# Reworked end of the last batch in the gated FFN: final down-projection order, split output layernorm, tail adds and stores

A Trainium2 kernel in raw Bass, reviewed for correctness before it was run.

## The reference

~~~python
import numpy as np
import jax
import jax.numpy as jnp
def _softmax(x, axis=-1):
    return jax.nn.softmax(x, axis=axis)
def _gelu(x):
    return jax.nn.gelu(x, approximate=True)
def _silu(x):
    return jax.nn.silu(x)
def _sigmoid(x):
    return jax.nn.sigmoid(x)
def _layernorm(x, axis=-1, eps=1e-05):
    m = jnp.mean(x, axis=axis, keepdims=True)
    v = jnp.var(x, axis=axis, keepdims=True)
    return (x - m) / jnp.sqrt(v + eps)
def _scatter_add(tgt, idx, src, axis=0):
    return tgt.at[idx].add(src)
def _segment_sum(src, seg, n):
    return jax.ops.segment_sum(src, seg, n)
kernel_name = 'mk_sandwich_d2_jaxref_r4_b7c72c'
def setup_inputs(seed: int=0):
    np.random.seed(seed)
    _w = jnp.asarray
    def _L0_attn_setup():
        import jax, jax.numpy as jnp
        import numpy as np
        key = jax.random.key(seed)
        B, C, N = (8, 64, 512)
        x = jax.random.normal(key, (B, C, N), dtype=jnp.float32)
        return {'x': x}
    _L0_attn_in = _L0_attn_setup()
    def _L0_ffn_setup():
        import math
        import jax, jax.numpy as jnp
        import numpy as np
        DIM = 512
        RANK = 8
        B, T = (4, 1024)
        def _orthogonal(key, n):
            a = jax.random.normal(key, (n, n), dtype=jnp.float32)
            q, r = jnp.linalg.qr(a)
            q = q * jnp.sign(jnp.diagonal(r))[None, :]
            return q
        key = jax.random.key(seed)
        kx, kf = jax.random.split(key)
        x = jax.random.normal(kx, (B, T, DIM), dtype=jnp.float32)
        fkeys = jax.random.split(kf, RANK)
        factors = jnp.stack([_orthogonal(fkeys[r], DIM) * (r + 1) ** (-0.5) for r in range(RANK)])
        bias = jnp.zeros((DIM,), dtype=jnp.float32)
        return {'x': x, 'factors': factors, 'bias': bias}
    _L0_ffn_in = _L0_ffn_setup()
    def _L1_attn_setup():
        import jax, jax.numpy as jnp
        import numpy as np
        DIMS = 512
        HEAD_DIM = 64
        NUM_HEADS = DIMS // HEAD_DIM
        GQA_HEADS = 2
        EPS = 1e-08
        key = jax.random.key(seed)
        ks = jax.random.split(key, 6)
        b, s = (2, 512)
        kv_dims = HEAD_DIM * GQA_HEADS
        x = jax.random.normal(ks[0], (b, s, DIMS), dtype=jnp.float32)
        Wq = jax.random.normal(ks[1], (DIMS, DIMS), dtype=jnp.float32) * 0.02
        Wk = jax.random.normal(ks[2], (kv_dims, DIMS), dtype=jnp.float32) * 0.02
        Wv = jax.random.normal(ks[3], (kv_dims, DIMS), dtype=jnp.float32) * 0.02
        Wo = jax.random.normal(ks[4], (DIMS, DIMS), dtype=jnp.float32) * 0.02
        norm_scale = jnp.ones((DIMS,), dtype=jnp.float32)
        split_scale = jnp.full((DIMS,), 0.1, dtype=jnp.float32)
        return {'x': x, 'norm_scale': norm_scale, 'split_scale': split_scale, 'Wq': Wq, 'Wk': Wk, 'Wv': Wv, 'Wo': Wo}
    _L1_attn_in = _L1_attn_setup()
    def _L1_ffn_setup():
        import jax, jax.numpy as jnp
        import numpy as np
        HIDDEN = 512
        INTER = 1408
        B, S = (2, 512)
        def _ternary(key, shape):
            return jax.random.randint(key, shape, -1, 2).astype(jnp.float32)
        key = jax.random.key(seed)
        ks = jax.random.split(key, 7)
        x = jax.random.normal(ks[0], (B, S, HIDDEN), dtype=jnp.float32)
        gate_w = _ternary(ks[1], (INTER, HIDDEN))
        up_w = _ternary(ks[2], (INTER, HIDDEN))
        down_w = _ternary(ks[3], (HIDDEN, INTER))
        gate_s = jax.random.uniform(ks[4], (INTER,), minval=0.01, maxval=0.1, dtype=jnp.float32)
        up_s = jax.random.uniform(ks[5], (INTER,), minval=0.01, maxval=0.1, dtype=jnp.float32)
        down_s = jax.random.uniform(ks[6], (HIDDEN,), minval=0.01, maxval=0.1, dtype=jnp.float32)
        return {'x': x, 'gate_w': gate_w, 'up_w': up_w, 'down_w': down_w, 'gate_s': gate_s, 'up_s': up_s, 'down_s': down_s}
    _L1_ffn_in = _L1_ffn_setup()
    _d = {'L0_attn_x': _L0_attn_in['x'], 'L0_ffn_factors': _L0_ffn_in['factors'], 'L0_ffn_bias': _L0_ffn_in['bias'], 'L1_attn_norm_scale': _L1_attn_in['norm_scale'], 'L1_attn_split_scale': _L1_attn_in['split_scale'], 'L1_attn_Wq': _L1_attn_in['Wq'], 'L1_attn_Wk': _L1_attn_in['Wk'], 'L1_attn_Wv': _L1_attn_in['Wv'], 'L1_attn_Wo': _L1_attn_in['Wo'], 'L1_ffn_gate_w': _L1_ffn_in['gate_w'], 'L1_ffn_up_w': _L1_ffn_in['up_w'], 'L1_ffn_down_w': _L1_ffn_in['down_w'], 'L1_ffn_gate_s': _L1_ffn_in['gate_s'], 'L1_ffn_up_s': _L1_ffn_in['up_s'], 'L1_ffn_down_s': _L1_ffn_in['down_s']}
    _x0 = _d['L0_attn_x']
    _d['L0_attn_x'] = jax.random.normal(jax.random.fold_in(jax.random.key(seed), 1), (8, 512, 512), dtype=_x0.dtype)
    del _x0
    return _d
def reference(L0_attn_x, L0_ffn_factors, L0_ffn_bias, L1_attn_norm_scale, L1_attn_split_scale, L1_attn_Wq, L1_attn_Wk, L1_attn_Wv, L1_attn_Wo, L1_ffn_gate_w, L1_ffn_up_w, L1_ffn_down_w, L1_ffn_gate_s, L1_ffn_up_s, L1_ffn_down_s):
    def _L0_attn_ref(x):
        import jax, jax.numpy as jnp
        import numpy as np
        scores = jnp.einsum('bci,bcj->bij', x, x)
        weights = jax.nn.softmax(scores, axis=-1)
        context = jnp.einsum('bij,bcj->bci', weights, x)
        return context
    def _L0_ffn_ref(x, factors, bias):
        import math
        import jax, jax.numpy as jnp
        import numpy as np
        DIM = 512
        RANK = 8
        B, T = (4, 1024)
        def _orthogonal(key, n):
            a = jax.random.normal(key, (n, n), dtype=jnp.float32)
            q, r = jnp.linalg.qr(a)
            q = q * jnp.sign(jnp.diagonal(r))[None, :]
            return q
        rank = factors.shape[0]
        mixed = jnp.einsum('btd,rde->bte', x, factors)
        mixed = mixed / math.sqrt(rank) + bias
        return mixed
    def _L1_attn_ref(x, norm_scale, split_scale, Wq, Wk, Wv, Wo):
        import jax, jax.numpy as jnp
        import numpy as np
        DIMS = 512
        HEAD_DIM = 64
        NUM_HEADS = DIMS // HEAD_DIM
        GQA_HEADS = 2
        EPS = 1e-08
        b, s, d = x.shape
        H, G, dh = (NUM_HEADS, GQA_HEADS, HEAD_DIM)
        hpg = H // G
        nrm = jnp.linalg.norm(x, axis=-1, keepdims=True) * d ** (-0.5)
        h = norm_scale * x / (nrm + EPS) * split_scale
        q = (h @ Wq.T).reshape(b, s, H, dh)
        k = (h @ Wk.T).reshape(b, s, G, dh)
        v = (h @ Wv.T).reshape(b, s, G, dh)
        q = q.transpose(0, 2, 1, 3).reshape(b, G, hpg, s, dh)
        k = k.transpose(0, 2, 1, 3)
        v = v.transpose(0, 2, 1, 3)
        scores = jnp.einsum('bghsd,bgtd->bghst', q, k) / np.float32(np.sqrt(dh))
        attn = jax.nn.softmax(scores, axis=-1)
        out = jnp.einsum('bghst,bgtd->bghsd', attn, v)
        out = out.reshape(b, H, s, dh).transpose(0, 2, 1, 3).reshape(b, s, H * dh)
        return x + out @ Wo.T
    def _L1_ffn_ref(x, gate_w, up_w, down_w, gate_s, up_s, down_s):
        import jax, jax.numpy as jnp
        import numpy as np
        HIDDEN = 512
        INTER = 1408
        B, S = (2, 512)
        def _ternary(key, shape):
            return jax.random.randint(key, shape, -1, 2).astype(jnp.float32)
        b, s, h = x.shape
        xf = x.reshape(b * s, h)
        g = jnp.einsum('th,ih->ti', xf, gate_w) * gate_s
        u = jnp.einsum('th,ih->ti', xf, up_w) * up_s
        hdn = jax.nn.silu(g) * u
        out = jnp.einsum('ti,hi->th', hdn, down_w) * down_s
        return out.reshape(b, s, -1)
    x = L0_attn_x
    x = x + _layernorm(_L0_attn_ref(_layernorm(x, axis=-1)), axis=-1)
    x = x + _layernorm(_L0_ffn_ref(_layernorm(x, axis=-1), L0_ffn_factors, L0_ffn_bias), axis=-1)
    x = x + _layernorm(_L1_attn_ref(_layernorm(x, axis=-1), L1_attn_norm_scale, L1_attn_split_scale, L1_attn_Wq, L1_attn_Wk, L1_attn_Wv, L1_attn_Wo), axis=-1)
    x = x + _layernorm(_L1_ffn_ref(_layernorm(x, axis=-1), L1_ffn_gate_w, L1_ffn_up_w, L1_ffn_down_w, L1_ffn_gate_s, L1_ffn_up_s, L1_ffn_down_s), axis=-1)
    return x
_drawn_inputs = setup_inputs
def setup_inputs(seed=0):
    import zlib
    import numpy as np
    out = dict(_drawn_inputs(seed))
    spreads = {'L0_ffn_bias': (0.0, 0.1),
     'L1_attn_norm_scale': (1.0, 0.6),
     'L1_attn_split_scale': (0.10000000149011612, 0.6)}
    factors = {'L1_attn_Wq': 8.0, 'L1_attn_Wk': 8.0, 'L1_attn_Wv': 8.0, 'L1_attn_Wo': 8.0}
    for name, (base, spread) in spreads.items():
        noise = np.random.default_rng([zlib.crc32(name.encode()), seed]).standard_normal(out[name].shape)
        drawn = base * np.exp(spread * noise) if base else spread * noise
        out[name] = jnp.asarray(drawn.astype(out[name].dtype))
    for name, factor in factors.items():
        out[name] = (out[name] * factor).astype(out[name].dtype)
    return out
~~~

## The kernel before

This version passed the check below.

Parts that the change does not touch are left out, as marked.

~~~python
from contextlib import ExitStack
import concourse.bass as bass
from concourse import mybir
P = 128
B = 8
N = 512
T = N // P
HEADS = 8
GROUPS = 2
DH = 64
HPG = HEADS // GROUPS
INTER = 1408
IT = INTER // P
RANK = 8
EPS = 1e-5
EPS_RMS = 1e-8
F32 = mybir.dt.float32
F32R = mybir.dt.float32r
I32 = mybir.dt.int32
U16 = mybir.dt.uint16
ALU = mybir.AluOpType
ACT = mybir.ActivationFunctionType
AX = mybir.AxisListType.X
# ... lines 24 to 67 left out
class FirstNorm:
    def __init__(self, nc, s, stack, name):
        def sb(what, shape):
            return stack.enter_context(nc.sbuf_tensor(f"{name}_{what}", shape, F32, side="right"))
        def sem(what):
            return s.stack.enter_context(nc.semaphore(f"{name}_{what}"))
# ... lines 74 to 89 left out
def attention_and_map(nc, s, resident, x_in, xt_in, factors, bias, x_out, attention_buffers, following):
    if True:
        def sb(name, shape, dt=F32):
            return resident.enter_context(nc.sbuf_tensor(name, shape, dt))
        def sem(name):
            return s.stack.enter_context(nc.semaphore("a0_" + name))
# ... lines 96 to 135 left out
        score = [s.banks.enter_context(nc.psum_tensor(f"score{i}", [P, N], F32)) for i in range(2)]
        turned = [s.banks.enter_context(nc.psum_tensor(f"turned{i}", [P, N], F32)) for i in range(2)]
        context = [s.banks.enter_context(nc.psum_tensor(f"context{i}", [P, N], F32)) for i in range(T)]
# ... lines 139 to 157 left out
        def map_sem(name):
            return s.stack.enter_context(nc.semaphore("f0_" + name))
# ... lines 160 to 346 left out
        def _(act):
            def hi_of_xn(b, p, t):
# ... lines 349 to 354 left out
                nc.scalar.activation(xh[p][:, t, :], s.x[:, b * T + t, :], ACT.Identity, bias=shift[:, t:t + 1],
                                     scale=rs[:, t:t + 1]).then_inc(xh_ready, 1)
            def copy_upper(b, t):
                act.wait_ge(scored, b * T + t + 1)
# ... lines 359 to 372 left out
            def hi_of_prob(b, p, g):
                act.wait_ge(turn_ready, b * T + g + 1)
                nc.scalar.copy(pth[p][:, :, block_at(g)], blocks_of(turned[g % 2][:, :])).then_inc(hi_ready, 1)
            def norm(b, t):
                act.wait_ge(oscales, b * 2 + t // 2 + 1)
                if b == B - 1 and t >= 4:
                    act.wait_ge(last_added, t - 4 + 1)
                elif b * T + t >= 4:
                    act.wait_ge(added, b * T + t - 4 + 1)
                nc.scalar.activation(normed[:, t % 4, :], context[t][:, :], ACT.Identity,
                                     bias=oshift[:, t:t + 1], scale=ors[:, t:t + 1]).then_inc(ctx_normed, 1)
            def map_xn(b, p, tiles):
                if tiles[0] == 0:
# ... lines 386 to 390 left out
                for t in tiles:
                    nc.scalar.activation(m_xn[p][:, t, :], s.x[:, b * T + t, :], ACT.Identity,
                                         bias=m_shift[:, t:t + 1], scale=m_rs[:, t:t + 1]).then_inc(m_xn_ready, 1)
            def map_hi(b, p, t):
                act.wait_ge(m_turn_ready, b * T + t + 1)
# ... lines 396 to 400 left out
            def map_norm(b, t):
                if t == 0:
                    act.wait_ge(m_oscales, b + 1)
                if b == 0:
                    act.wait_ge(last_added, t + 1)
                else:
                    act.wait_ge(m_added, (b - 1) * T + t + 1)
                nc.scalar.activation(normed[:, t, :], mixed[:, t, :], ACT.Identity,
                                     bias=m_oshift[:, t:t + 1], scale=m_ors[:, t:t + 1]).then_inc(m_normed, 1)
            for t in range(T):
                hi_of_xn(0, 0, t)
# ... lines 412 to 477 left out
            def query_weights_hi(k):
# ... lines 479 to 481 left out
                nc.scalar.activation(g.wqh[:, k, :], s.prob[:, k, :], ACT.Identity,
                                     scale=s.feature[:, 3, k:k + 1]).then_inc(g.wq_hi, 1)
            def key_value_weights_hi(k):
                if k == 0:
# ... lines 486 to 504 left out
        def _(dve):
# ... lines 506 to 549 left out
            def output_stats(b, t):
                dve.wait_ge(ctx_ready, b * T + t + 1)
                tile = nc.vector.bn_stats(obn[:, t, :], context[t][:, :])
                if t % 2 == 1:
                    h = t // 2
                    tile.then_inc(own_obn, 1)
                    dve.wait_ge(own_obn, b * 2 + h + 1)
                    if b > 0:
                        dve.wait_ge(oscales, b * 2 + h - 1)
                    for t in (2 * h, 2 * h + 1):
                        last = nc.vector.bn_aggr(omv[:, t, :], obn[:, t, :])
                    last.then_inc(ostats, 1)
            def map_tile_stats(b, t):
                if b == 0 and t == 0:
# ... lines 564 to 582 left out
            def mixed_of(b, t):
# ... lines 584 to 588 left out
                nc.vector.scalar_tensor_tensor(out=mixed[:, t, :], in0=mix[t][:, :], scalar=RANK ** -0.5,
                                               in1=bias_rows[:, :], op0=ALU.mult, op1=ALU.add).then_inc(mixed_ready, 1)
            def map_tile_output_stats(b, t):
                dve.wait_ge(mixed_ready, b * T + t + 1)
# ... lines 593 to 608 left out
            def body(b, p, first, last):
# ... lines 610 to 671 left out
                if last:
                    lo_of_prob(b, p, 2)
                    lo_of_prob(b, p, 3)
            def add_last(t):
                dve.wait_ge(ctx_normed, (B - 1) * T + t + 1)
                x = s.x[:, (B - 1) * T + t, :]
                nc.vector.tensor_tensor(x, x, normed[:, t % 4, :], ALU.add).then_inc(last_added, 1)
            written_out(body)
            output_stats(B - 2, 3)
# ... lines 681 to 692 left out
            def attention_features():
                dve.wait_ge(s.w_loaded, 6 * 16)
                nc.vector.tensor_tensor(s.feature[:, 2, :], s.feature[:, 0, :], s.feature[:, 1, :],
                                        ALU.mult).then_inc(g.features_ready, 1)
                dve.wait_ge(g.features_ready, 1)
                nc.vector.tensor_scalar(s.feature[:, 3, :], s.feature[:, 2, :], DH ** -0.5, None,
                                        ALU.mult).then_inc(g.features_ready, 1)
            def query_weights_lo(k):
                if k == 0:
# ... lines 702 to 852 left out
def prepare(nc, s):
    s.identity = s.stack.enter_context(nc.sbuf_tensor("identity", [P, P], F32))
    s.minus_half = s.stack.enter_context(nc.sbuf_tensor("minus_half", [P, T], F32))
    s.minus_one = s.stack.enter_context(nc.sbuf_tensor("minus_one", [P, T], F32))
    s.eps_rms = s.stack.enter_context(nc.sbuf_tensor("eps_rms", [P, T], F32))
    s.waits_passed = s.stack.enter_context(nc.semaphore("waits_passed"))
    zeroed = s.stack.enter_context(nc.semaphore("identity_zeroed"))
# ... lines 860 to 869 left out
HALF = (slice(0, DH), slice(DH, P))
UNITS = HEADS * T
TURN_LAG = 4
OUT_LAG = 9
SUM_LAG = OUT_LAG + 2
NAMES = ["v", "q1", "q2", "q3", "h0", "h1", "wo0", "wo1", "h2", "h3", "wo2", "k", "wo3", "q0", "vt"]
SPLIT = [name for name in NAMES if name[0] != "w"]
OWN = ("v", "q1", "q2", "q3")
IN_LAST = OWN + ("h0", "h1", "h2", "h3")
FIRST_SCALES = (0, 1)
STATS = (17, 18, 21, 22)
SCALES = (31, 0)
H = (5, 6, 8, 11)
CONVERT = (25, 26, 32, 39)
SHARE, SHARE_AT_END, SHARE_BESIDE_OUT = 8, 7, 3
LAST_MAP = (0, 1, 2, 3)
PIECES = 3 * IT
MAP_PIECES, LAST_MAP_PIECES = (0, 0, 2, 2, 0, 0, 0, 2), 2
STEP_PIECES = [(20, 26, 28, 30)] * 4 + [(20, 28, 30)] * 3
BY_MAP = sum(MAP_PIECES) + LAST_MAP_PIECES
assert BY_MAP + sum(len(steps) for steps in STEP_PIECES) == PIECES
LOW_COLUMN, LOW_COUNT = 1, 4
HIGH_WEIGHTS = (12, 13, 15, 17, 21, 24)
LOW_WEIGHTS = (14, 16, 18, 20, 22, 25)
INNER_FROM = 26
TILES_AHEAD = 2
assert max(LOW_WEIGHTS) < INNER_FROM
OUTPUT_WEIGHTS = (14, 16, 18, 20)
# ... lines 898 to 923 left out
SHARES, END = side_schedule()
AHEAD = len(SPLIT) - len(OWN)
WO = [END[f"wo{t}"] for t in range(T)]
RESIDUAL = [at - 1 for at in WO]
NORM = [WO[1] + 4, WO[1] + 5, WO[3] + 4, WO[3] + 5]
ADD = [at + 1 for at in NORM]
LAG = {"vt": 1}
BEHIND_EXP = {"h0": 1, "vt": 0}
FREED_FIRST, LOW_SOON = "wo1", "h2"
# ... lines 933 to 971 left out
def attention_fetch(nc, s, stack, norm_scale, split_scale, wq_t, wk_t, wv_t, wo_t, x_in):
    def sb(name, shape):
        return stack.enter_context(nc.sbuf_tensor("g_" + name, shape, F32, side="right"))
# ... lines 975 to 979 left out
    s.piece_loaded = [s.stack.enter_context(nc.semaphore(f"f1_piece_loaded{i}")) for i in range(T + 2)]
    s.piece_read, s.lo_step, s.lo_turned = [
        s.stack.enter_context(nc.semaphore("f1_" + name)) for name in ("piece_read", "lo_step", "lo_turned")]
    s.w_loaded = s.stack.enter_context(nc.semaphore("a1_w_loaded"))
    s.x_first_loaded = s.stack.enter_context(nc.semaphore("a1_x_first_loaded"))
# ... lines 985 to 994 left out
def attention_tensors(nc, s, stack):
    def sb(name, shape, dt=F32):
        return stack.enter_context(nc.sbuf_tensor("g_" + name, shape, dt))
    g = Shared()
    KV = GROUPS * DH
# ... lines 1000 to 1022 left out
    def sem(name):
        return s.stack.enter_context(nc.semaphore("a1_" + name))
# ... lines 1025 to 1028 left out
def grouped_attention(nc, s, x_in, x_out, gated, norm_in):
    if True:
        def sem(name):
            return s.stack.enter_context(nc.semaphore("a1_" + name))
# ... lines 1033 to 1067 left out
        def _(sp):
            def store(b):
                if isinstance(b, int) and b == B - 1:
                    sp.wait_ge(last_added, T)
                else:
                    sp.wait_ge(added, (b + 2) * T)
# ... lines 1074 to 1143 left out
        def _(pool):
# ... lines 1145 to 1147 left out
            def scales_of(b, p, part):
                at = b * 6
                if part == 0:
# ... lines 1151 to 1157 left out
                    nc.gpsimd.tensor_copy(var[:, 1, :], mv[:, :, 1])
                    nc.gpsimd.tensor_scalar(shift[:, :], mv[:, :, 0], -1.0, None, ALU.mult).then_inc(pool_step, 1)
                    pool.wait_ge(pool_step, at + 1)
                    nc.gpsimd.tensor_tensor(power[:, :, :], var[:, :, :], exponents[:, :, :],
# ... lines 1162 to 1166 left out
                elif part == 1:
                    nc.gpsimd.tensor_tensor(rms[:, :], power[:, 1, :], power[:, 0, :], ALU.mult).then_inc(pool_step, 1)
                    pool.wait_ge(pool_step, at + 3)
                    nc.gpsimd.tensor_tensor(rms[:, :], rms[:, :], s.eps_rms[:, :], ALU.add).then_inc(pool_step, 1)
# ... lines 1171 to 1173 left out
                    pool.wait_ge(pool_step, at + 5)
                    nc.gpsimd.tensor_tensor(hs[:, :], power[:, 0, :], inv_rms[:, :], ALU.mult).then_inc(pool_step, 1)
                    nc.gpsimd.tensor_tensor(hshift[:, :], shift[:, :], inv_rms[:, :],
                                            ALU.mult).then_inc(scales, 1)
            def keep_scales(b, p):
                if b > 1:
# ... lines 1180 to 1183 left out
            def normalise(g, u):
                wait_alone(pool, s, inv_ready, g + 1)
                at = u % 4
                nc.gpsimd.tensor_scalar(prob[:, at, :], prob[:, at, :], inv_sum[:, at:at + 1],
                                        1.0, ALU.mult, ALU.mult).then_inc(prob_ready, 1)
            def lo_of_output(b, m):
                pool.wait_ge(oh_ready, b * T + m + 1)
# ... lines 1191 to 1194 left out
            def residual(b, p, t):
# ... lines 1196 to 1199 left out
                nc.gpsimd.tensor_scalar(xn[:, t % 2, :], res[:, t, :], kept[:, p, 0, t:t + 1], 1.0,
                                        ALU.mult, ALU.mult).then_inc(xn_ready, 1)
            def output_scales(b, i):
                half = slice(2 * i, 2 * i + 2)
                pool.wait_ge(ostats, 2 * b + i + 1)
                row_scales(nc, s, pool, omv[:, half, :], ove[:, half], ors[:, half], oshift[:, half],
                           s.minus_half[:, half], opool, b * 4 + i * 2).then_inc(oscales, 1)
            def add(b, t):
                pool.wait_ge(normed_ready, b * T + t + 1)
# ... lines 1209 to 1271 left out
        def _(act):
            def h_of(b, p, t):
# ... lines 1274 to 1280 left out
                nc.scalar.activation(h[:, t % 2, :], x[:, p, t, :], ACT.Identity, bias=offset[:, t:t + 1],
                                     scale=factor[:, t:t + 1]).then_inc(h_ready, 1)
            def hi_of(b, p, name):
                act.wait_ge(side_ready, side_use(b, name) + 1)
# ... lines 1285 to 1301 left out
            def exp(g, u, first):
# ... lines 1303 to 1306 left out
                nc.scalar.activation(prob[:, at, :], score[u % 2][:, :], ACT.Exp, bias=neg_max[:, at:at + 1],
                                     scale=1.0, accum_out=row_sum[:, at:at + 1]).then_inc(exp_ready, 1)
            def v_lo_of(head, hd):
                act.wait_ge(out_ready, head + 1)
                nc.scalar.copy(v_lo_part[:, hd % 2, :], output[HALF[1], :]).then_inc(part_ready, 1)
            def output_weights_hi(k):
                if k == 0:
                    act.wait_ge(rest.mix_ready, B * T)
                nc.scalar.copy(woh[:, k, :], total[:, k, :]).then_inc(own.wo_hi, 1)
            def norm(b, t):
                if t % 2 == 0:
                    act.wait_ge(oscales, 2 * b + t // 2 + 1)
                nc.scalar.activation(total[:, t, :], total[:, t, :], ACT.Identity,
                                     bias=oshift[:, t:t + 1], scale=ors[:, t:t + 1]).then_inc(normed_ready, 1)
            gated.act_counts(act)
            act.wait_ge(x_loaded[0], 16)
# ... lines 1323 to 1396 left out
        def _(dve):
            def stats_of(b, p, t):
# ... lines 1399 to 1406 left out
                if t == T - 1:
# ... lines 1408 to 1413 left out
                    last.then_inc(stats, 1)
            def lo_of(b, p, name, part=None):
                dve.wait_ge(side_hi, side_split(b, name))
                if name == "vt":
# ... lines 1418 to 1447 left out
            def total_stats(b, use, t):
                dve.wait_ge(side_free, use + 1)
                nc.vector.bn_stats(obn[:, t, :], total[:, t, :]).then_inc(total_ready, 1)
                if t % 2 == 1:
                    dve.wait_ge(total_ready, b * T + t + 1 + 2)
                    for t in (t - 1, t):
                        last = nc.vector.bn_aggr(omv[:, t, :], obn[:, t, :])
                    last.then_inc(ostats, 1)
            def sum_of(b, hd):
                dve.wait_ge(part_ready, b * HEADS + hd + 1)
# ... lines 1458 to 1473 left out
            def low_count():
                dve.wait_ge(s.lo_turned, 16)
                nc.vector.reduce_max(s.lo_most, lo_row, AX).then_inc(s.lo_step, 1)
                dve.wait_ge(s.lo_step, 2)
                nc.vector.tensor_scalar(s.lo_counts, s.lo_most, 0.0, None, ALU.is_gt).then_inc(s.lo_step, 1)
            dve.sem_inc(total_ready, 2)
            gated.dve_counts(dve)
# ... lines 1481 to 1501 left out
            def step(b, p, u, first, last, drain):
# ... lines 1503 to 1523 left out
                if not (first and turn_u < 0) and not (drain and turn_u >= 0):
# ... lines 1525 to 1527 left out
                    nc.vector.tensor_tensor(ptl[:, at, :, cols], blocks_of(turned[(g - TURN_LAG) % 3][:, :]),
                                            pth[:, at, :, cols].bitcast(F32), ALU.subtract).then_inc(lo_ready, 1)
                if END[LOW_SOON] + 1 == u and side_runs(LOW_SOON, first, last, drain):
                    lo_of(b, p, LOW_SOON)
# ... lines 1532 to 1556 left out
            written_out(body)
            def add_last(t):
                dve.wait_ge(normed_ready, (B - 1) * T + t + 1)
                nc.vector.tensor_tensor(res[:, t, :], res[:, t, :], total[:, t, :], ALU.add).then_inc(last_added, 1)
            def last_total(t):
                total_of(B - 1, side_use(B, f"wo{t}"), t)
# ... lines 1563 to 1588 left out
        def _(pe):
# ... lines 1590 to 1654 left out
            pe.wait_ge(rest.lo_ready, B * T)
            def step(b, p, u, first, last, drain, between=None):
                g = b * UNITS + u
                turn_u = u - TURN_LAG
# ... lines 1659 to 1749 left out
INNER_PAIRS = IT + T // 2
# ... lines 1751 to 1756 left out
class Gated:
    def __init__(self, nc, s, stack, weights, gate_s, up_s, down_s, x_in, out, norm_in):
# ... lines 1759 to 1761 left out
        def sem(name):
            return s.stack.enter_context(nc.semaphore("f1_" + name))
# ... lines 1764 to 1793 left out
    def tensors(self, nc, stack, prefix, kind):
        def sb(name, shape, dt=F32):
            return stack.enter_context(nc.sbuf_tensor(prefix + name, shape, dt))
# ... lines 1797 to 1824 left out
    def load_weights(self, sp, i):
        if i >= 4:
            sp.wait_ge(self.wh_ready, parts_done(i - 4))
        for j, src in enumerate(self.weights):
            sp.dma_start(self.raw[i][:, 1, j, :], src[i, :, :]).then_inc(self.raw_loaded[i % 4], 16)
    def load_scales(self, sp):
        gate_s, up_s, down_s = self.scale_in
        for dst, src in ((self.inner_scale[:, 0, :], gate_s), (self.inner_scale[:, 1, :], up_s),
                         (self.down_scale[:, :], down_s.partition_broadcast(P))):
            sp.dma_start(dst, src).then_inc(self.scale_loaded, 16)
    def sync_rest(self, sp):
        def body(b, p, last):
            sp.wait_ge(self.added, (b + 1) * T)
            sp.dma_start(rows_of(self.out, b - 1), self.x[:, 1 - p, :, :]).then_inc(self.stored, 16)
            if not last:
                sp.wait_ge(self.stored, b * 16)
                self.load_x(sp, b + 1, 1 - p)
        self.later_batches(sp, body)
        for t in (0, 2, 1, 3):
            sp.wait_ge(*((self.last_added, t + 1) if t < 2 else (self.last_shifted, t - 1)))
            sp.dma_start(self.out[B - 1, t * P:(t + 1) * P, :], self.x[:, (B - 1) % 2, t, :]).then_inc(self.stored, 16)
        sp.wait_ge(self.stored, (B - 1 + T) * 16)
    def pool_counts(self, pool):
        pool.sem_inc(self.added, T)
        pool.sem_inc(self.pool_step, 2)
        pool.sem_inc(self.scales, 1)
    def lo_of_hidden(self, pool, b, p, i):
        at = (i + p) % 2
        pool.wait_ge(self.hh_ready, b * IT + i + 1)
        self.nc.gpsimd.tensor_tensor(self.hl[:, at, :], self.hidden[:, at, :], self.hh[:, at, :].bitcast(F32),
                                     ALU.subtract).then_inc(self.hl_ready, 1)
    def scales_of(self, pool, b):
        pool.wait_ge(self.xn_ready, b * T)
        wait_alone(pool, self.s, self.stats, b + 1)
        row_scales(self.nc, self.s, pool, self.mv, self.ve[:, :], self.rs[:, :], self.shift[:, :],
                   self.s.minus_half[:, :], self.pool_step, b * 2).then_inc(self.scales, 1)
    def output_scales(self, pool, b):
        wait_alone(pool, self.s, self.ostats, b + 1)
        row_scales(self.nc, self.s, pool, self.omv, self.ove[:, :], self.ors[:, :], self.oshift[:, :],
                   self.s.minus_half[:, :], self.opool, b * 2).then_inc(self.oscales, 1)
    def add(self, pool, b, p, t):
        pool.wait_ge(self.normed, b * T + t + 1)
        x = self.x[:, p, t, :]
        self.nc.gpsimd.tensor_tensor(x, x, self.y[:, t, :], ALU.add).then_inc(self.added, 1)
    def pool_rest(self, pool):
        for i in range(2, IT):
            self.lo_of_hidden(pool, 0, 0, i)
            if i == 9:
                self.scales_of(pool, 1)
        def body(b, p, last):
            for i in range(IT):
                if i == 1:
                    self.output_scales(pool, b - 1)
                if 2 <= i < 2 + T:
                    self.add(pool, b - 1, 1 - p, i - 2)
                if i == 9 and not last:
                    self.scales_of(pool, b + 1)
                self.lo_of_hidden(pool, b, p, i)
        self.later_batches(pool, body)
        self.output_scales(pool, B - 1)
    def act_counts(self, act):
        act.sem_inc(self.xn_ready, T)
        act.sem_inc(self.th_ready, T)
    def high_part(self, act, i, j):
        if j == 0:
            act.wait_ge(self.raw_loaded[i % 4], (i // 4 + 1) * 48)
        self.nc.scalar.copy(self.w[i][:, 0, j, :], self.raw[i][:, 1, j, :]).then_inc(self.wh_ready, 1)
    def high_tile(self, act, i):
        act.wait_ge(self.raw_loaded[i % 4], (i // 4 + 1) * 48)
        self.nc.scalar.copy(self.w[i][:, 0, :, :], self.raw[i][:, 1, :, :]).then_inc(self.wh_ready, 1)
    def silu_of(self, act, b, p, i, first):
        act.wait_ge(self.gate_ready, b * IT + i + 1)
        if not (first and i < 2):
            act.wait_ge(self.hidden_ready, b * IT + i - 1)
        self.nc.scalar.activation(self.silu[:, (i + p) % 2, :], self.inner[pair_at(p, i)][:, :], ACT.Silu,
                                  scale=self.inner_scale[:, 0, i:i + 1]).then_inc(self.silu_ready, 1)
    def normalised(self, act, b, p):
        act.wait_ge(self.scales, b + 1)
        act.wait_ge(self.turn_ready, b * T)
        for t in range(T):
            self.nc.scalar.activation(self.xn[t], self.x[:, p, t, :], ACT.Identity, bias=self.shift[:, t:t + 1],
                                      scale=self.rs[:, t:t + 1]).then_inc(self.xn_ready, 1)
    def hi_of_xt(self, act, b, p, t):
        if t == 0:
            act.wait_ge(self.up_ready, b * IT)
        act.wait_ge(self.turn_ready, b * T + t + 1)
        self.nc.scalar.copy(self.xth[:, :, t * P:(t + 1) * P],
                            blocks_of(self.inner[turn_bank(p, t)][:, :])).then_inc(self.th_ready, 1)
    def norm(self, act, b, t):
        if t == 0:
            act.wait_ge(self.oscales, b + 1)
        self.nc.scalar.activation(self.y[:, t, :], self.y[:, t, :], ACT.Identity, bias=self.oshift[:, t:t + 1],
                                  scale=self.ors[:, t:t + 1]).then_inc(self.normed, 1)
    def act_rest(self, act):
        for i in range(4, IT):
            if i + 2 < IT:
                self.high_tile(act, i + 2)
            self.silu_of(act, 0, 0, i, True)
        self.normalised(act, 1, 1)
        for t in range(T):
            self.hi_of_xt(act, 1, 1, t)
        def body(b, p, last):
            for i in range(IT):
                self.silu_of(act, b, p, i, False)
                if 2 <= i < 2 + T:
                    self.norm(act, b - 1, i - 2)
            if not last:
                self.normalised(act, b + 1, 1 - p)
                for t in range(T):
                    self.hi_of_xt(act, b + 1, 1 - p, t)
        self.later_batches(act, body)
        for t in (0, 1):
            self.norm(act, B - 1, t)
        for n, t in enumerate((2, 3)):
            act.wait_ge(self.scaled_sum, n + 1)
            last_x = self.x[:, (B - 1) % 2, t, :]
            self.nc.scalar.activation(last_x, last_x, ACT.Identity, bias=self.oshift[:, t:t + 1],
                                      scale=1.0).then_inc(self.last_shifted, 1)
    def dve_counts(self, dve):
        dve.sem_inc(self.own_bn, 1)
        dve.sem_inc(self.stats, 1)
        dve.sem_inc(self.tl_ready, T)
    def low_part(self, dve, i, j):
        dve.wait_ge(self.wh_ready, 3 * i + j + 1)
        self.nc.vector.tensor_tensor(self.w[i][:, 1, j, :], self.raw[i][:, 1, j, :], self.w[i][:, 0, j, :].bitcast(F32),
                                     ALU.subtract).then_inc(self.wl_ready, 1)
    def low_tile(self, dve, i):
        dve.wait_ge(self.wh_ready, parts_done(i))
        self.nc.vector.tensor_tensor(self.w[i][:, 1, :, :], self.raw[i][:, 1, :, :], self.w[i][:, 0, :, :].bitcast(F32),
                                     ALU.subtract).then_inc(self.wl_ready, 1)
    def hidden_of(self, dve, b, p, i, first):
        dve.wait_ge(self.up_ready, b * IT + i + 1)
        dve.wait_ge(self.silu_ready, b * IT + i + 1)
        if not (first and i < 2):
            dve.wait_ge(self.hl_ready, b * IT + i - 1)
        at = (i + p) % 2
        self.nc.vector.scalar_tensor_tensor(out=self.hidden[:, at, :], in0=self.inner[pair_at(p, i) + 1][:, :],
                                            scalar=self.inner_scale[:, 1, i:i + 1], in1=self.silu[:, at, :],
                                            op0=ALU.mult, op1=ALU.mult).then_inc(self.hidden_ready, 1)
    def hi_of_hidden(self, dve, b, p, i, first):
        at = (i + p) % 2
        if not (first and i < 2):
            dve.wait_ge(self.down_used, b * IT + i - 1)
        dve.wait_ge(self.hidden_ready, b * IT + i + 1)
        self.nc.vector.tensor_copy(self.hh[:, at, :], self.hidden[:, at, :]).then_inc(self.hh_ready, 1)
    def stats_of(self, dve, b, p):
        dve.wait_ge(self.x_loaded[p], (b - p) * 8 + 16)
# ... lines 1972 to 1980 left out
    def lo_of_xt(self, dve, b, p, t):
        dve.wait_ge(self.th_ready, b * T + t + 1)
        cols = slice(t * P, (t + 1) * P)
        self.nc.vector.tensor_tensor(self.xtl[:, :, cols], blocks_of(self.inner[turn_bank(p, t)][:, :]),
                                     self.xth[:, :, cols].bitcast(F32), ALU.subtract).then_inc(self.tl_ready, 1)
    def y_of(self, dve, b, t, last=False):
        if last:
            dve.wait_ge(self.last_down, t + 1)
        else:
            dve.wait_ge(self.down_used, (b + 1) * IT)
        dve.wait_ge(self.added, b * T + t + 1)
        self.nc.vector.tensor_tensor(self.y[:, t, :], self.down[t][:, :], self.down_scale[:, :],
                                     ALU.mult).then_inc(self.y_ready, 1)
    def tile_output_stats(self, dve, b, t):
        dve.wait_ge(self.y_ready, b * T + t + 1)
        return self.nc.vector.bn_stats(self.obn[:, t, :], self.y[:, t, :])
    def output_stats(self, dve, b):
        for t in range(T):
            last = self.tile_output_stats(dve, b, t)
        last.then_inc(self.own_obn, 1)
        wait_alone(dve, self.s, self.own_obn, b + 1)
        for t in range(T):
            last = self.nc.vector.bn_aggr(self.omv[:, t, :], self.obn[:, t, :])
        last.then_inc(self.ostats, 1)
    def dve_rest(self, dve):
        for i in range(4, IT):
# ... lines 2007 to 2010 left out
                self.stats_of(dve, 1, 1)
        for t in range(T):
            self.lo_of_xt(dve, 1, 1, t)
        def body(b, p, last):
            for i in range(IT):
                if i == 0:
                    for t in range(T):
                        self.y_of(dve, b - 1, t)
                self.hidden_of(dve, b, p, i, False)
                self.hi_of_hidden(dve, b, p, i, False)
                if i == 0:
                    self.output_stats(dve, b - 1)
                if i == 8 and not last:
                    self.stats_of(dve, b + 1, 1 - p)
            if not last:
                for t in range(T):
                    self.lo_of_xt(dve, b + 1, 1 - p, t)
        self.later_batches(dve, body)
        for t in range(T):
            self.y_of(dve, B - 1, t, True)
            if t > 0:
                self.tile_output_stats(dve, B - 1, t - 1)
        self.tile_output_stats(dve, B - 1, T - 1).then_inc(self.own_obn, 1)
        dve.wait_ge(self.own_obn, B)
        for t in range(T):
            last = self.nc.vector.bn_aggr(self.omv[:, t, :], self.obn[:, t, :])
        last.then_inc(self.ostats, 1)
        dve.wait_ge(self.oscales, B)
        for t in (2, 3):
            last_x = self.x[:, (B - 1) % 2, t, :]
            self.nc.vector.scalar_tensor_tensor(out=last_x, in0=self.y[:, t, :], scalar=self.ors[:, t:t + 1],
                                                in1=last_x, op0=ALU.mult, op1=ALU.add).then_inc(self.scaled_sum, 1)
        for t in (0, 1):
            dve.wait_ge(self.normed, (B - 1) * T + t + 1)
            last_x = self.x[:, (B - 1) % 2, t, :]
            self.nc.vector.tensor_tensor(last_x, last_x, self.y[:, t, :], ALU.add).then_inc(self.last_added, 1)
    def pe_counts(self, pe):
        pe.sem_inc(self.turn_ready, T)
    def turn(self, pe, b, p, t):
        pe.wait_ge(self.xn_ready, b * T + t + 1)
        pe.wait_ge(self.hidden_ready, b * IT - 1 + t // 2)
        for k in range(T):
            cols = slice(k * P, (k + 1) * P)
            last = self.nc.tensor.transpose(self.inner[turn_bank(p, t)][:, cols], self.xn[t][:, cols],
                                            self.s.identity[:, :])
        last.then_inc(self.turn_ready, 1)
    def inner_part(self, pe, p, i, j, blocks, with_lo):
        w = self.w[i]
        for k in blocks:
            cols = slice(k * P, (k + 1) * P)
            pairs = [(w[:, 0, j, cols], self.xth[:, k, :]), (w[:, 0, j, cols], self.xtl[:, k, :])]
            if with_lo:
                pairs.append((w[:, 1, j, cols], self.xth[:, k, :]))
            for n, (lhsT, rhs) in enumerate(pairs):
                last = self.nc.tensor.matmul(self.inner[pair_at(p, i) + j][:, :], lhsT, rhs,
                                             start=(k == 0 and n == 0), stop=(k == T - 1 and n == len(pairs) - 1))
        if k == T - 1:
            last.then_inc((self.gate_ready, self.up_ready)[j], 1)
    def weights_of(self, pe, i, with_lo):
        pe.wait_ge(self.wl_ready if with_lo else self.wh_ready, parts_done(i))
    def inner_of(self, pe, b, p, i, with_lo):
        if i == 0:
            pe.wait_ge(self.tl_ready, (b + 1) * T)
        if i >= 2:
            pe.wait_ge(self.hidden_ready, b * IT + i - 1)
        for j in range(2):
            self.inner_part(pe, p, i, j, range(T), with_lo)
    def down_of(self, pe, b, p, i, with_lo, bank_free=None, last_of_all=False):
        pe.wait_ge(self.hl_ready, b * IT + i + 1)
        if i == 0 and bank_free is None:
            pe.wait_ge(self.y_ready, b * T)
        at = (i + p) % 2
        for t in range(T):
            if bank_free is not None:
                pe.wait_ge(*bank_free[t])
            cols = slice(t * P, (t + 1) * P)
            hh, hl, wh, wl = self.hh[:, at, cols], self.hl[:, at, cols], self.w[i][:, 0, 2, :], self.w[i][:, 1, 2, :]
            halves = ((hh, wh), (hl, wh), (hh, wl)) if with_lo else ((hh, wh), (hl, wh))
            for n, (l, r) in enumerate(halves):
                last = self.nc.tensor.matmul(self.down[t][:, :], l, r, start=(i == 0 and n == 0),
                                             stop=(i == IT - 1 and n == len(halves) - 1))
            if last_of_all:
                last.then_inc(self.last_down, 1)
        if not last_of_all:
            last.then_inc(self.down_used, 1)
    def pe_rest(self, pe, with_lo):
        for i in range(4, IT):
            self.weights_of(pe, i, with_lo)
            self.inner_of(pe, 0, 0, i, with_lo)
            self.down_of(pe, 0, 0, i - 2, with_lo)
        self.down_of(pe, 0, 0, IT - 2, with_lo)
        for t in range(T):
            self.turn(pe, 1, 1, t)
        self.down_of(pe, 0, 0, IT - 1, with_lo)
        def body(b, p, last):
            for i in range(IT):
                self.inner_of(pe, b, p, i, with_lo)
                if last and i == IT - 1:
                    self.down_of(pe, b, p, i - 2, with_lo)
                if i > 0 and not (last and i == IT - 2):
                    self.down_of(pe, b, p, i - 1, with_lo)
            if not last:
                for t in range(T):
                    self.turn(pe, b + 1, 1 - p, t)
            self.down_of(pe, b, p, IT - 1, with_lo, last_of_all=last)
        self.later_batches(pe, body)
def four_blocks(nc, x_in, xt_in, factors, bias, norm_scale, split_scale, wq_t, wk_t, wv_t, wo_t,
                gate_t, up_t, down_t, gate_s, up_s, down_s, out):
    x_mixed = nc.dram_tensor("x_mixed", [B, N, N], F32).ap()
    x_attended = nc.dram_tensor("x_attended", [B, N, N], F32).ap()
    with ExitStack() as stack:
        s = Shared()
        s.stack = stack
        prepare(nc, s)
        attention_norm = FirstNorm(nc, s, stack, "a1_norm")
        ffn_norm = FirstNorm(nc, s, stack, "f1_norm")
        with ExitStack() as tensors, ExitStack() as started, ExitStack() as banks, nc.Block() as s.block:
            s.banks = banks
            def attention_buffers():
                s.gated_weights = (gate_t, up_t, down_t)
                spare = attention_norm.shift
                s.lo_column, s.lo_most, s.lo_counts = spare[:, 0:1], spare[0:1, 1:2], spare[0:1, 2:3].bitcast(I32)
                s.rms = attention_norm.rs
                s.x_pair = stack.enter_context(nc.sbuf_tensor("x_pair", [P, 2, T, N], F32, side="right"))
# ... lines 2135 to 2143 left out
def kernel(L0_attn_x, L0_ffn_factors, L0_ffn_bias, L1_attn_norm_scale, L1_attn_split_scale,
# ... lines 2145 to 2163 left out
    args = [nc.dram_tensor(name, a.shape, F32, kind="ExternalInput").ap() for name, a in arrays.items()]
    out = nc.dram_tensor("out", (B, N, N), F32, kind="ExternalOutput")
# ... lines 2166 to 2169 left out
~~~

## The change

The end of the last batch is shortened so that its layernorm begins before the whole down-projection is finished. The tensor engine takes the last two inner tiles together, one output row tile at a time, and uses the high half of the hidden values before the low half is ready. Statistics and scales are then computed for row tiles 0–1 and 2–3 separately. The final normalise-and-add work is divided between the scalar and vector engines, and each tile is stored as it completes.

~~~diff
--- before.py
+++ after.py
@@ -1839,10 +1839,10 @@
             if not last:
                 sp.wait_ge(self.stored, b * 16)
                 self.load_x(sp, b + 1, 1 - p)
         self.later_batches(sp, body)
-        for t in (0, 2, 1, 3):
-            sp.wait_ge(*((self.last_added, t + 1) if t < 2 else (self.last_shifted, t - 1)))
+        for t in (0, 1, 3, 2):
+            sp.wait_ge(*((self.last_shifted, 1) if t == 2 else (self.last_added, (1, 2, None, 3)[t])))
             sp.dma_start(self.out[B - 1, t * P:(t + 1) * P, :], self.x[:, (B - 1) % 2, t, :]).then_inc(self.stored, 16)
         sp.wait_ge(self.stored, (B - 1 + T) * 16)
     def pool_counts(self, pool):
         pool.sem_inc(self.added, T)
@@ -1880,9 +1880,13 @@
                 if i == 9 and not last:
                     self.scales_of(pool, b + 1)
                 self.lo_of_hidden(pool, b, p, i)
         self.later_batches(pool, body)
-        self.output_scales(pool, B - 1)
+        for half in range(2):
+            at = slice(2 * half, 2 * half + 2)
+            pool.wait_ge(self.ostats, B + half)
+            row_scales(self.nc, self.s, pool, self.omv[:, at, :], self.ove[:, at], self.ors[:, at], self.oshift[:, at],
+                       self.s.minus_half[:, at], self.opool, (B - 1 + half) * 2).then_inc(self.oscales, 1)
     def act_counts(self, act):
         act.sem_inc(self.xn_ready, T)
         act.sem_inc(self.th_ready, T)
     def high_part(self, act, i, j):
@@ -1932,15 +1936,16 @@
                 self.normalised(act, b + 1, 1 - p)
                 for t in range(T):
                     self.hi_of_xt(act, b + 1, 1 - p, t)
         self.later_batches(act, body)
-        for t in (0, 1):
-            self.norm(act, B - 1, t)
-        for n, t in enumerate((2, 3)):
-            act.wait_ge(self.scaled_sum, n + 1)
-            last_x = self.x[:, (B - 1) % 2, t, :]
-            self.nc.scalar.activation(last_x, last_x, ACT.Identity, bias=self.oshift[:, t:t + 1],
-                                      scale=1.0).then_inc(self.last_shifted, 1)
+        self.norm(act, B - 1, 0)
+        self.norm(act, B - 1, 1)
+        act.wait_ge(self.oscales, B + 1)
+        self.norm(act, B - 1, 3)
+        act.wait_ge(self.scaled_sum, 1)
+        last_x = self.x[:, (B - 1) % 2, 2, :]
+        self.nc.scalar.activation(last_x, last_x, ACT.Identity, bias=self.oshift[:, 2:3],
+                                  scale=1.0).then_inc(self.last_shifted, 1)
     def dve_counts(self, dve):
         dve.sem_inc(self.own_bn, 1)
         dve.sem_inc(self.stats, 1)
         dve.sem_inc(self.tl_ready, T)
@@ -2025,26 +2030,28 @@
             if not last:
                 for t in range(T):
                     self.lo_of_xt(dve, b + 1, 1 - p, t)
         self.later_batches(dve, body)
-        for t in range(T):
-            self.y_of(dve, B - 1, t, True)
-            if t > 0:
-                self.tile_output_stats(dve, B - 1, t - 1)
-        self.tile_output_stats(dve, B - 1, T - 1).then_inc(self.own_obn, 1)
-        dve.wait_ge(self.own_obn, B)
-        for t in range(T):
-            last = self.nc.vector.bn_aggr(self.omv[:, t, :], self.obn[:, t, :])
-        last.then_inc(self.ostats, 1)
-        dve.wait_ge(self.oscales, B)
-        for t in (2, 3):
-            last_x = self.x[:, (B - 1) % 2, t, :]
-            self.nc.vector.scalar_tensor_tensor(out=last_x, in0=self.y[:, t, :], scalar=self.ors[:, t:t + 1],
-                                                in1=last_x, op0=ALU.mult, op1=ALU.add).then_inc(self.scaled_sum, 1)
-        for t in (0, 1):
-            dve.wait_ge(self.normed, (B - 1) * T + t + 1)
+        for half in range(2):
+            self.y_of(dve, B - 1, 2 * half, True)
+            self.y_of(dve, B - 1, 2 * half + 1, True)
+            self.tile_output_stats(dve, B - 1, 2 * half)
+            self.tile_output_stats(dve, B - 1, 2 * half + 1).then_inc(self.own_obn, 1)
+            dve.wait_ge(self.own_obn, B + half)
+            for t in (2 * half, 2 * half + 1):
+                last = self.nc.vector.bn_aggr(self.omv[:, t, :], self.obn[:, t, :])
+            last.then_inc(self.ostats, 1)
+        def add_last(t):
+            dve.wait_ge(self.normed, (B - 1) * T + (0, 1, None, 2)[t] + 1)
             last_x = self.x[:, (B - 1) % 2, t, :]
             self.nc.vector.tensor_tensor(last_x, last_x, self.y[:, t, :], ALU.add).then_inc(self.last_added, 1)
+        add_last(0)
+        add_last(1)
+        dve.wait_ge(self.oscales, B + 1)
+        last_x = self.x[:, (B - 1) % 2, 2, :]
+        self.nc.vector.scalar_tensor_tensor(out=last_x, in0=self.y[:, 2, :], scalar=self.ors[:, 2:3],
+                                            in1=last_x, op0=ALU.mult, op1=ALU.add).then_inc(self.scaled_sum, 1)
+        add_last(3)
     def pe_counts(self, pe):
         pe.sem_inc(self.turn_ready, T)
     def turn(self, pe, b, p, t):
         pe.wait_ge(self.xn_ready, b * T + t + 1)
@@ -2074,9 +2081,9 @@
         if i >= 2:
             pe.wait_ge(self.hidden_ready, b * IT + i - 1)
         for j in range(2):
             self.inner_part(pe, p, i, j, range(T), with_lo)
-    def down_of(self, pe, b, p, i, with_lo, bank_free=None, last_of_all=False):
+    def down_of(self, pe, b, p, i, with_lo, bank_free=None):
         pe.wait_ge(self.hl_ready, b * IT + i + 1)
         if i == 0 and bank_free is None:
             pe.wait_ge(self.y_ready, b * T)
         at = (i + p) % 2
@@ -2088,12 +2095,24 @@
             halves = ((hh, wh), (hl, wh), (hh, wl)) if with_lo else ((hh, wh), (hl, wh))
             for n, (l, r) in enumerate(halves):
                 last = self.nc.tensor.matmul(self.down[t][:, :], l, r, start=(i == 0 and n == 0),
                                              stop=(i == IT - 1 and n == len(halves) - 1))
-            if last_of_all:
-                last.then_inc(self.last_down, 1)
-        if not last_of_all:
-            last.then_inc(self.down_used, 1)
+        last.then_inc(self.down_used, 1)
+    def last_two_downs(self, pe, b, p, with_lo):
+        for t in range(T):
+            cols = slice(t * P, (t + 1) * P)
+            for i in (IT - 2, IT - 1):
+                at = (i + p) % 2
+                hh, hl, wh, wl = self.hh[:, at, cols], self.hl[:, at, cols], self.w[i][:, 0, 2, :], self.w[i][:, 1, 2, :]
+                if t == 0:
+                    pe.wait_ge(self.hh_ready, b * IT + i + 1)
+                self.nc.tensor.matmul(self.down[t][:, :], hh, wh, start=False, stop=False)
+                if with_lo:
+                    self.nc.tensor.matmul(self.down[t][:, :], hh, wl, start=False, stop=False)
+                if t == 0:
+                    pe.wait_ge(self.hl_ready, b * IT + i + 1)
+                last = self.nc.tensor.matmul(self.down[t][:, :], hl, wh, start=False, stop=(i == IT - 1))
+            last.then_inc(self.last_down, 1)
     def pe_rest(self, pe, with_lo):
         for i in range(4, IT):
             self.weights_of(pe, i, with_lo)
             self.inner_of(pe, 0, 0, i, with_lo)
@@ -2106,14 +2125,16 @@
             for i in range(IT):
                 self.inner_of(pe, b, p, i, with_lo)
                 if last and i == IT - 1:
                     self.down_of(pe, b, p, i - 2, with_lo)
-                if i > 0 and not (last and i == IT - 2):
+                if i > 0 and not (last and i >= IT - 2):
                     self.down_of(pe, b, p, i - 1, with_lo)
-            if not last:
+            if last:
+                self.last_two_downs(pe, b, p, with_lo)
+            else:
                 for t in range(T):
                     self.turn(pe, b + 1, 1 - p, t)
-            self.down_of(pe, b, p, IT - 1, with_lo, last_of_all=last)
+                self.down_of(pe, b, p, IT - 1, with_lo)
         self.later_batches(pe, body)
 def four_blocks(nc, x_in, xt_in, factors, bias, norm_scale, split_scale, wq_t, wk_t, wv_t, wo_t,
                 gate_t, up_t, down_t, gate_s, up_s, down_s, out):
     x_mixed = nc.dram_tensor("x_mixed", [B, N, N], F32).ap()
~~~

## The check

The check is the build for the chip, then a run in the instruction-level simulator with its race detector on. The run must end, and the outputs must be finite and agree with the reference within bounds. The ways it can end:

A. it passes
B. a data race: two accesses to the same memory (SBUF, PSUM or DRAM) that nothing orders, a PSUM bank conflict among them
C. a semaphore race: a wait that different increments can meet, or an increment or clear that is not ordered with a wait and can change what the wait sees
D. deadlock or hang: instructions wait on each other for ever, whether the build finds the cycle, the simulator stops, or the run times out
E. NaN or inf turns up in an output or on the way
F. wrong values: finite, but they differ from the reference by more than the check allows
G. a read of memory that was never written or still holds another tile's data, or an access out of bounds
H. the build refuses the kernel: no space, an operand or instruction that the hardware rules do not allow, or a check of the builder such as low-precision accumulation
I. the chip stops the program with an error

## The review, before the run

The numbers used are B=8, T=4, IT=11, with last batch b=7 and p=1.

**PE order and accumulation.** In the last body, `not (last and i >= IT - 2)` drops the ordinary call at i=9 and i=10. The branch for `i == IT - 1` still issues `down_of` for 8, and 7 was issued at i=8. `last_two_downs` then adds 9 and 10, so each inner tile is accumulated exactly once into each `down[t]`. `start=False` is right because tile 0 opened the group. `stop` falls on the `hl·wh` product of i=10, the last matmul into that bank. Both `with_lo` variants issue the same products as before.

**hh/hl slots.** Slot `(i+p)%2` is 0 for i=9 and 1 for i=10, so both tiles are live in separate slots.
- `hi_of_hidden(10)` waits `down_used >= 77+9 = 86`, which `down_of(8)` reaches.
- The last batch now gives nine `down_used` increments, and no visible wait needs more. `y_of` for the last batch waits on `last_down` instead.
- PE reads `hh` after `hh_ready >= 87` and 88, and `hl` after `hl_ready >= 87` and 88. These are the formulas that Pool and the old `down_of` use.
- The waits stand only at t==0, but PE is in order and nothing rewrites the slots afterwards.

**Deadlock on the way in.** `hidden_of(10)` needs `up_ready` 88 (from `inner_of(10)`, already issued), `silu_ready` 88 and `hl_ready` 86. None of these depends on `last_two_downs`.

**PSUM.** `last.then_inc(self.last_down, 1)` runs once per t, giving 1 to 4. `y_of` waits for t+1 before it reads `down[t]`, while PE is already in another bank.

**Statistics semaphores.** Seven increments precede the tail on each of `own_obn`, `ostats` and `oscales`.
- The halves raise `own_obn` to 8 and 9, matching `B + half`.
- `ostats` goes to 8 and 9, matching the Pool waits.
- `oscales` goes to 8 and 9. `norm(act, 7, 0)` waits 8; ACT before tile 3 and DVE before tile 2 wait 9.
- `y_ready` is 29 and 30 before the first pair of `bn_stats`, then 31 and 32.

**`row_scales` base.** The attention block calls it per half with `b * 4 + i * 2`, so one call uses two steps. Here the bases are 14 and 16, and earlier batches leave `opool` at 14. These are consistent.

**Half against half.** While Pool works on `omv[:, 0:2]`, DVE writes `omv[:, 2:4]` and `obn[:, 2:4]`, which are disjoint. Pool writes `ors` and `oshift` columns 2–3 while ACT reads columns 0–1, also disjoint. Reuse from batch 6 is ordered by `added` in `y_of`, which follows `normed`, `oscales` and `ostats`. The replacement of `wait_alone` by `pool.wait_ge` matches the attention block's own `output_scales`.

**Tail.** `normed` stands at 28. ACT does tiles 0, 1, 3, giving 29, 30, 31, and `(0, 1, None, 2)[t]` waits for those values. ACT issues `norm(3)` before it waits on `scaled_sum`. DVE issues the tile 2 product before it waits for `normed` 31. There is no cycle.

In-place `y[:, 0]`, `y[:, 1]` and `y[:, 3]` are rewritten only after their `bn_stats`, through `own_obn`, `ostats` and `oscales`. Tile 2 keeps the old chain: DVE multiply and add, then the ACT shift.

**Stores.** `last_added` is 1, 2, 3 for tiles 0, 1, 3, and SP waits for 1, 2, 3. Tile 2 waits `last_shifted` 1. Four stores keep the final count at `(B - 1 + T) * 16`.

**Numerics and build.** Only the summation order and the path of tile 3 change, and the formulas are equal. Slices such as `self.omv[:, at, :]` have the form already used in the attention block. The one visible caller that passed `last_of_all` has been changed.

**Least trusted place.** The early use of `hh` in `last_two_downs` with its new PE wait on `hh_ready` deserves the least trust, followed by the unseen body of `row_scales`. The counts close in both.

Chances: A 92%, B 2.5%, C 1%, D 1.5%, E 0.5%, F 1%, G 0.5%, H 0.7%, I 0.3%.

Forecast: A

## The result

The version passed the check. It also gave the right result on a Trainium2 chip.

## Which parts matter

Each of these was run through the same check:

- the change without its part at lines 1936 to 1942 (from `for t in (0, 1):`) of the kernel before: deadlocked ("DeadlockException: Deadlock detected! / simulate(): machine quiescent with 7 timeline(s) still parked — deadlock: /   core 0 I-10787: parked on SemWait { wait: SyncWait { sync_type: semaphore, id: 217, ant_name: Some("f1_normed"), wait_mode: sem_ge_imm, wait_value: Some(31), wait_reg: None }, receive_overhead_ns: 7 }")
- the change without its part at lines 2029 to 2047 (from `for t in range(T):`) of the kernel before: deadlocked ("DeadlockException: Deadlock detected! / simulate(): machine quiescent with 11 timeline(s) still parked — deadlock: /   core 0 I-18506: parked on DeviceAcquire { device: Engine { engine: Pool, component: WAIT_STAGE }, role: OTHER, parts: DeviceParts { mask: 65535, mode: 0 } }")

## Why

The version passed the check and gave the right result on a Trainium2 chip. The counts below start from the visible code, with B=8, T=4, IT=11 and last batch b=7.

**ACT and DVE at the tail.** Seven earlier batches leave `normed` at 28. ACT raises it for tiles 0, 1 and 3, so it reaches 29, 30 and 31. DVE waits for those values through `(0, 1, None, 2)[t] + 1`. The product for tile 2 stands before `add_last(3)` on DVE, and `norm(act, B - 1, 3)` stands before the `scaled_sum` wait on ACT, so neither engine waits for something behind its own wait.

The first left-out run decides this place. Old ACT runs norms 0 and 1, waits for `scaled_sum` 1, shifts tile 2, then waits for `scaled_sum` 2. New DVE does `add_last(0)`, `add_last(1)`, the tile 2 product (`scaled_sum` 1), then `add_last(3)`. `normed` stops at 30, and the tool printed `f1_normed` with wait_value 31, the wait in `add_last(3)`. By the code, ACT is stuck at `scaled_sum` 2. Each wait lacks an increment that the mixture no longer contains.

**Two halves of statistics.** `own_obn`, `ostats` and `oscales` each enter the tail at 7. New DVE raises `own_obn` and `ostats` to 8 and 9, and Pool waits on `B + half`, then raises `oscales` to 8 and 9.

The second left-out run fits this. Old DVE issues every `y_of`, raises `ostats` once to 8 and waits for `oscales` 8, which Pool's first half grants. Pool then waits for `ostats` 9, which nothing raises. ACT's wait for `oscales` 9 follows from that. The printed line shows an instruction that cannot acquire Pool's WAIT_STAGE. It names no semaphore, so the link to `ostats` is derived from the code.

**Scales read by ACT.** `norm` waits on `oscales` only when `t == 0`. Tile 3's columns are therefore guarded by the explicit `act.wait_ge(self.oscales, B + 1)`. Without it, ACT could read column 3 while Pool writes it, or before (not run). DVE has the same wait before it uses `self.ors[:, 2:3]`.

**Down-projection.** `down_of` covers inner tiles 0 to 8 of the last batch, and `last_two_downs` covers 9 and 10. `down_used` ends at 86. The largest wait on it is in `hi_of_hidden` for tile 10, 77 + 9 = 86, so the count meets it with none to spare. Dropping `down_of` of tile 8 would leave 85, and the wait for `hh_ready` 88 would never pass (not run).

Tiles 9 and 10 use slots 0 and 1 of `hh` and `hl`. PE waits for `hh_ready` and `hl_ready` 87, then 88, before the matching products at `t == 0`. The later t need no wait, because PE is in order and the slots are not refilled. `start=False` keeps the nine earlier contributions. By the PSUM page, a first-matmul flag here would clear the bank's bits and overwrite the sum without an error (not run).

**Stores.** SP waits for `last_added` 1, 2 and 3 for tiles 0, 1 and 3, and for `last_shifted` 1 for tile 2. The old SP lines would want `last_shifted` 2, which is no longer reached (not run).

**Not settled.** No run shown leaves out the SP, Pool or PE part alone. By the code, the old PE part still raises `last_down` four times, so it might work with the rest (not run). The body of `row_scales` is left out above; its two steps per call are inferred from the bases used by the attention block. No timing is shown, so whether the tail became shorter is open.

## On a chip

The simulator pass alone would have left open whether the chip gives the same result; the stated run on a Trainium2 chip closes that for the result it checked. Nothing shown gives a time on the chip, and one right result does not cover every interleaving of the engines; the ordering rests on the waits in the code and on the race detector's pass.

## The review in hindsight

The forecast was right, and it rested on counting. The deciding step was the tail count: "ACT does tiles 0, 1, 3, giving 29, 30, 31, and `(0, 1, None, 2)[t]` waits for those values." The first left-out run printed that very wait, `f1_normed` at 31, once ACT no longer supplied the third increment. The review also put the two engines in code order, ACT's `norm(3)` before its `scaled_sum` wait and DVE's product before its wait for 31, and so closed the cycle question.

The split of the statistics was counted the same way, to 8 and 9 on `own_obn`, `ostats` and `oscales`. The second left-out run fits that count.

It gave least trust to the early use of `hh` on PE and to the unseen `row_scales`. No run shown tests either alone, so the runs shown neither support nor contradict that ranking. No real flaw shows. The statement that earlier batches leave `opool` at 14 depends on two steps per call, which the review inferred openly from the attention block.

## What to carry to other kernels

When a loop's last trip is split into parts, recount every semaphore from its value on entry, and match each new wait to the increments that bring the semaphore to its value. The waits and increments of such a change belong together: with only one engine's part left out, each of the two runs above ended in a deadlock. When a helper waits only for its first tile, as `norm` does with `t == 0`, check that tiles whose inputs now arrive later have their own wait. When matmuls of an open PSUM group are moved, check that the first-matmul flag still falls on the first matmul issued for the group in its bank and on no later one of that group, since the PSUM page says a mistake gives wrong numbers and no error.
